# A change to a kernel

A Trainium2 kernel in Tile for eight cores. Each change is traced through the code before it is run; then its result is given, and at the end why.

## The inputs

From the reference program:

~~~python
kernel_name = 'mk_adaln_d1_jaxref_r8_784c1a'
~~~

The reference program's inputs, by name, type and shape, before any split over the cores:

~~~text
L0_attn_x: bfloat16 [4, 512, 128]
L0_attn_Wq: bfloat16 [128, 128]
L0_attn_Wk: bfloat16 [128, 128]
L0_attn_Wv: bfloat16 [128, 128]
L0_attn_Wg: bfloat16 [128, 128]
L0_attn_Wo: bfloat16 [128, 128]
L0_attn_gn_w: bfloat16 [128]
L0_attn_gn_b: bfloat16 [128]
L0_ffn_W1: bfloat16 [8, 128, 256]
L0_ffn_b1: bfloat16 [8, 256]
L0_ffn_W3: bfloat16 [8, 128, 256]
L0_ffn_b3: bfloat16 [8, 256]
L0_ffn_W2: bfloat16 [8, 256, 128]
L0_ffn_b2: bfloat16 [8, 128]
L0_ffn_Wg: bfloat16 [128, 8]
L0_ffn_bg: bfloat16 [8]
L0_ffn_Wf: bfloat16 [128, 128]
L0_ffn_bf: bfloat16 [128]
L0_c: bfloat16 [4, 128]
L0_wmod: bfloat16 [128, 768]
~~~

## The kernel

This version passes the check below.

~~~python
import numpy as np
import ml_dtypes
from concourse import bass, mybir
F32 = mybir.dt.float32
BF16 = mybir.dt.bfloat16
ALU = mybir.AluOpType
ACTF = mybir.ActivationFunctionType
PSUM = bass.MemoryType.PSUM
_BD = ("core_a", "core_b")
def input_shard_spec():
    return {
        "L0_attn_x": (_BD, None, None),
        "L0_c": (_BD, None),
    }
def _tables():
    bf = ml_dtypes.bfloat16
    P = np.arange(128)
    head = P // 8
    d = P % 8
    ident = np.eye(128)
    perm = np.zeros((128, 128))
    for h in range(16):
        for i in range(4):
            perm[h * 8 + i + 4, h * 8 + i] = -1.0
            perm[h * 8 + i, h * 8 + i + 4] = 1.0
    same = (head[:, None] == head[None, :]).astype(np.float64)
    b8 = same / 8.0
    cent = ident - b8
    mean = np.full((128, 128), 1.0 / 128.0)
    causal = (P[:, None] % 32 <= np.arange(32)[None, :]).astype(np.float64)
    smask = (((P % 32) // 8)[:, None] == np.arange(4)[None, :]).astype(np.float64)
    con1 = np.concatenate([ident, perm, cent], axis=1)
    con2 = np.concatenate(
        [np.repeat(smask, 32, axis=1), ident - mean, mean, b8] + [causal] * 8 + [same, same], axis=1
    )
    inv = 1.0 / 10000.0 ** (np.arange(0, 8, 2) / 8.0)
    f = inv[d % 4]
    gam = 1.0 - 2.0 ** (-5.0 - head)
    lg = np.log(gam)
    def tab(t, sign, scale):
        ang = t[None, :] * f[:, None]
        w = np.exp(sign * t[None, :] * lg[:, None]) * scale
        return np.stack([np.cos(ang) * w, np.sin(ang) * w], axis=1)
    t = np.arange(256, dtype=np.float64)
    q = tab(t, 1.0, 8 ** -0.5)
    k = tab(t, -1.0, 1.0)
    rope = np.stack([k, q], axis=1).reshape(128, 1024)
    dyn = np.zeros((2, 128, 768))
    dyn[0, :, 0:128] = ident
    dyn[1, :, 128:256] = ident
    pk = tab(t - 256.0, -1.0, 1.0)
    dyn[1, :, 256:] = pk.transpose(2, 1, 0).reshape(128, 512)
    return con1.astype(bf), con2.astype(bf), rope.astype(bf), dyn.reshape(256, 768).astype(bf)
def kernel(tc, ins, outs):
    nc = tc.nc
    con1_np, con2_np, rope_np, dyn_np = _tables()
    con1_d = nc.inline_tensor(con1_np, name="kcon1")
    con2_d = nc.inline_tensor(con2_np, name="kcon2")
    rope_d = nc.inline_tensor(rope_np, name="krope")
    dyn_d = nc.inline_tensor(dyn_np, name="kdyn")
    with tc.tile_pool(name="wp", bufs=1) as wp, tc.tile_pool(name="pp", bufs=1, space=PSUM) as pp:
        def sb(shape, dt, name, tag=None, bufs=None):
            if tag is None:
                return wp.tile(shape, dt, name=name)
            return wp.tile(shape, dt, name=name, tag=tag, bufs=bufs)
        def bank(i, name, shape=(128, 512)):
            return pp.tile(list(shape), F32, name=name, tag="bank%d" % i)
        V, S, G, T = nc.vector, nc.scalar, nc.gpsimd, nc.tensor
        mm = T.matmul
        with tc.manual_schedule():
            x = sb([128, 2, 2, 128], BF16, "x")
            cT = sb([128, 1], BF16, "cT")
            con1 = sb([128, 384], BF16, "con1")
            wmod = sb([128, 768], BF16, "wmod")
            wk = sb([128, 128], BF16, "wk")
            wq = sb([128, 128], BF16, "wq")
            dyn = sb([128, 768], BF16, "dyn")
            rope = sb([128, 2, 2, 256], BF16, "rope")
            wv = sb([128, 128], BF16, "wv")
            wg = sb([128, 128], BF16, "wg")
            con2 = sb([128, 1024], BF16, "con2")
            ld = nc.sync.dma_start
            ld(out=x[:], in_=ins["L0_attn_x"][0].rearrange("(k p j) d -> p k j d", k=2, j=2))
            ld(out=cT[:], in_=ins["L0_c"].rearrange("o d -> d o"))
            ld(out=wmod[:], in_=ins["L0_wmod"][:, :])
            ld(out=con1[:], in_=con1_d[:, :])
            ld(out=wk[:], in_=ins["L0_attn_Wk"][:, :])
            ld(out=wq[:], in_=ins["L0_attn_Wq"][:, :])
            half = S.partition_id() % 2
            S.dma_start(out=dyn[:], in_=dyn_d[bass.ds(half * 128, 128), :])
            S.preload_act_table_set("natural_log_exp_and_others")
            G.dma_start(out=wv[:], in_=ins["L0_attn_Wv"][:, :])
            G.dma_start(out=wg[:], in_=ins["L0_attn_Wg"][:, :])
            G.dma_start(out=rope[:].rearrange("p a b c -> p (a b c)"), in_=rope_d[:, :])
            G.dma_start(out=con2[:], in_=con2_d[:, :])
            ident, perm, cent = con1[:, 0:128], con1[:, 128:256], con1[:, 256:384]
            sel = [dyn[:, 0:128], dyn[:, 128:256]]
            smask = con2[:, 0:128].rearrange("p (s j) -> p s j", s=4)
            cen2, mean2, b8 = con2[:, 128:256], con2[:, 256:384], con2[:, 384:512]
            emask = con2[:, 512:1024]
            same = con2[:, 768:896]
            wo = sb([128, 128], BF16, "wo")
            gnw = sb([128, 1], BF16, "gnw")
            gnb = sb([128, 1], BF16, "gnb")
            fg = sb([128, 8], BF16, "fg")
            b1 = sb([128, 8, 2], BF16, "b1")
            b3 = sb([128, 8, 2], BF16, "b3")
            bgz = sb([128, 8], BF16, "bgz")
            bf = sb([1, 128], BF16, "bf")
            bfz = sb([128, 128], BF16, "bfz")
            b2 = sb([8, 128], BF16, "b2")
            w1 = sb([128, 8, 256], BF16, "w1")
            w3 = sb([128, 8, 256], BF16, "w3")
            w2 = sb([128, 8, 2, 128], BF16, "w2")
            wf = sb([128, 128], BF16, "wf")
            epsc = sb([128, 1], F32, "epsc")
            onec = sb([128, 1], F32, "onec")
            ones = sb([128, 256], BF16, "ones")
            vblk = sb([128, 8, 4, 4, 8], BF16, "vblk")
            V.memset(ones[:], 1.0)
            V.memset(epsc[:], 1e-5)
            V.memset(onec[:], 1.0)
            V.memset(bgz[:], 0.0)
            V.memset(bfz[:], 0.0)
            V.memset(vblk[:], 0.0)
            ld(out=wo[:], in_=ins["L0_attn_Wo"][:, :])
            ld(out=gnb[:], in_=ins["L0_attn_gn_b"].rearrange("(d o) -> d o", o=1))
            ld(out=gnw[:], in_=ins["L0_attn_gn_w"].rearrange("(d o) -> d o", o=1))
            ld(out=wf[:], in_=ins["L0_ffn_Wf"][:, :])
            ld(out=w3[:], in_=ins["L0_ffn_W3"].rearrange("e d h -> d e h"))
            ld(out=w1[:], in_=ins["L0_ffn_W1"].rearrange("e d h -> d e h"))
            ld(out=b3[:], in_=ins["L0_ffn_b3"].rearrange("e (p b) -> p e b", b=2))
            ld(out=b1[:], in_=ins["L0_ffn_b1"].rearrange("e (p b) -> p e b", b=2))
            ld(out=fg[:], in_=ins["L0_ffn_Wg"][:, :])
            ld(out=bgz[0:1, :], in_=ins["L0_ffn_bg"].rearrange("(o e) -> o e", o=1))
            ld(out=bf[:], in_=ins["L0_ffn_bf"].rearrange("(o d) -> o d", o=1))
            ld(out=w2[:], in_=ins["L0_ffn_W2"].rearrange("e (p b) o -> p e b o", b=2))
            ld(out=b2[:], in_=ins["L0_ffn_b2"][:, :])
            dum = [bank(2, "dum")]
            def keep_warm(n):
                for _ in range(n):
                    mm(dum[0][:, 256:512], ones[:, 0:128], ones[:], start=True, stop=True, skip_group_check=True)
            keep_warm(14)
            cc = sb([128, 1], F32, "cc")
            ce = sb([128, 1], F32, "ce")
            V.tensor_scalar(cc[:], cT[:], -80.0, None, ALU.max)
            S.activation(ce[:], cc[:], ACTF.Exp, scale=-1.0)
            st = sb([128, 4, 6], F32, "st")
            mv = sb([128, 4, 2], F32, "mv")
            x4 = x[:].rearrange("p k j d -> p (k j) d")
            V.bn_stats(st[:, 0, :], x4[:, 0, :])
            V.tensor_scalar(ce[:], ce[:], 1.0, None, ALU.add)
            V.reciprocal(ce[:], ce[:])
            scf = sb([128, 1], F32, "scf")
            sc = sb([128, 2], BF16, "sc")
            V.tensor_tensor(scf[:], cc[:], ce[:], ALU.mult)
            V.tensor_copy(sc[:, 0:1], scf[:])
            V.tensor_tensor(sc[:, 1:2], scf[:], sc[:, 0:1], ALU.subtract)
            for t in range(1, 4):
                V.bn_stats(st[:, t, :], x4[:, t, :])
            for t in range(4):
                V.bn_aggr(mv[:, t, :], st[:, t, :])
            lnv = sb([128, 4], F32, "lnv")
            rs = sb([128, 4], F32, "rs")
            S.activation(lnv[:], mv[:, :, 1], ACTF.Ln, bias=epsc[:])
            S.activation(rs[:], lnv[:], ACTF.Exp, scale=-0.5)
            pmod = bank(0, "pmod")
            for i, j in ((0, 0), (1, 1), (2, 3), (3, 4), (8, 2)):
                for k in range(2):
                    mm(pmod[:, i:i + 1], wmod[:, j * 128:(j + 1) * 128], sc[:, k:k + 1], start=(k == 0), stop=(k == 1))
            for k in range(2):
                mm(
                    pmod[:, 9:137], sc[:, k:k + 1].to_broadcast([128, 128]), wmod[:, 640:768],
                    start=(k == 0), stop=(k == 1),
                )
            pw1 = bank(1, "pw1")
            mm(pw1[:, 0:256], wk[:], con1[:, 0:256], start=True, stop=True)
            mm(pw1[:, 256:512], wq[:], con1[:, 0:256], start=True, stop=True)
            kqT = sb([128, 2, 2, 128], BF16, "kqT")
            S.copy(kqT[:].rearrange("p a r d -> p (a r d)"), pw1[:])
            pw2 = dum[0] = bank(2, "pw2")
            mm(pw2[:, 0:128], wv[:], cent, start=True, stop=True)
            mm(pw2[:, 128:256], wg[:], ident, start=True, stop=True)
            vgT = sb([128, 2, 128], BF16, "vgT")
            mod = sb([128, 4], F32, "mod")
            V.tensor_copy(mod[:], pmod[:, 0:4])
            modv = mod[:].rearrange("p (a b) -> p a b", b=2)[:, :, 1]
            V.tensor_scalar(modv, modv, 1.0, None, ALU.add)
            xn = sb([128, 2, 2, 128], BF16, "xn")
            xn4 = xn[:].rearrange("p k j d -> p (k j) d")
            for t in range(4):
                V.tensor_scalar(
                    xn4[:, t, :], x4[:, t, :], mv[:, t, 0:1], rs[:, t:t + 1], ALU.subtract, ALU.mult
                )
            S.copy(vgT[:].rearrange("p a d -> p (a d)"), pw2[:, 0:256])
            keep_warm(6)
            pxt = bank(3, "pxt")
            pxp = bank(6, "pxp")
            for j in range(2):
                mm(pxp[:, 128 * j:128 + 128 * j], xn[:, 0, j, :], ident, start=True, stop=True)
            pxm = pxt[:, 0:256].rearrange("d (p j) -> d j p", j=2)
            for j in range(2):
                for k in range(2):
                    mm(pxm[:, j, :], xn[:, k, j, :], sel[k], start=(k == 0), stop=(k == 1))
            hm = sb([128, 256], BF16, "hm")
            hp = sb([128, 2, 128], BF16, "hp")
            V.tensor_scalar(hm[:], pxt[:, 0:256], mod[:, 1:2], mod[:, 0:1], ALU.mult, ALU.add)
            S.activation(
                hp[:].rearrange("p j k -> p (j k)"), pxp[:, 0:256], ACTF.Identity,
                bias=mod[:, 0:1], scale=mod[:, 1:2],
            )
            gabs = sb([128, 129], F32, "gabs")
            gsgn = sb([128, 129], F32, "gsgn")
            gr = sb([128, 129], F32, "gr")
            xc = sb([128, 4, 128], BF16, "xc")
            for t in range(4):
                G.tensor_scalar(xc[:, t, :], x4[:, t, :], mv[:, t, 0:1], None, ALU.subtract)
            pk = bank(4, "pk")
            pq = bank(5, "pq")
            for r in range(2):
                mm(pk[:, r * 256:r * 256 + 256], kqT[:, 0, r, :], hm[:], start=True, stop=True)
            for r in range(2):
                mm(pq[:, r * 256:r * 256 + 256], kqT[:, 1, r, :], hm[:], start=True, stop=True)
            keep_warm(0)
            pkp = bank(6, "pkp")
            for j in range(2):
                mm(
                    pkp[:, j * 256:j * 256 + 256], hp[:, j, :], kqT[:, 0].rearrange("p r d -> p (r d)"),
                    start=True, stop=True,
                )
            pv = bank(7, "pv")
            for j in range(2):
                mm(pv[:, 256 + j * 128:384 + j * 128], hp[:, j, :], vgT[:, 0, :], start=True, stop=True)
            for t in range(2):
                mm(pv[:, t * 128:t * 128 + 128], hm[:, t * 128:t * 128 + 128], vgT[:, 0, :], start=True, stop=True)
            pvr = bank(1, "pvr")
            wvs = vgT[:, 0, :].rearrange("p (g s e) -> p g s e", g=4, s=4)
            for c in range(8):
                for s in range(4):
                    mm(
                        pvr[32 * s:32 * s + 32, 32 * c:32 * c + 32], hm[:, 32 * c:32 * c + 32], wvs[:, :, s, :],
                        start=True, stop=True,
                    )
            pgt = dum[0] = bank(2, "pgt")
            mm(pgt[:, 0:256], vgT[:, 1, :], hm[:], start=True, stop=True)
            km = sb([128, 2, 256], BF16, "km")
            kr = sb([128, 256], BF16, "kr")
            kz = sb([128, 8, 4, 32], BF16, "kz")
            qs = sb([128, 2, 256], BF16, "qs")
            qm = sb([128, 2, 256], BF16, "qm")
            qr = sb([128, 256], BF16, "qr")
            S.copy(qs[:].rearrange("p a b -> p (a b)"), pq[:])
            V.tensor_tensor(km[:].rearrange("p a b -> p (a b)"), pk[:], rope[:, 0].rearrange("p a b -> p (a b)"), ALU.mult)
            V.tensor_tensor(kr[:], km[:, 0, :], km[:, 1, :], ALU.add)
            V.tensor_tensor(
                kz[:],
                kr[:].rearrange("p (c j) -> p c j", c=8).unsqueeze(2).to_broadcast([128, 8, 4, 32]),
                smask.unsqueeze(1).to_broadcast([128, 8, 4, 32]),
                ALU.mult,
            )
            G.tensor_tensor(qm[:], qs[:], rope[:, 1], ALU.mult)
            V.tensor_tensor(qr[:], qm[:, 0, :], qm[:, 1, :], ALU.add)
            gcl = sb([128, 256], F32, "gcl")
            V.tensor_scalar(gcl[:], pgt[:, 0:256], -80.0, None, ALU.max)
            S.activation(gabs[:], pmod[:, 8:137], ACTF.Abs, scale=2.0)
            V.tensor_scalar(gsgn[:], pmod[:, 8:137], 0.0, 0.5, ALU.is_ge, ALU.subtract)
            V.scalar_tensor_tensor(gr[:], gabs[:], 0.5, gsgn[:], ALU.max, ALU.mult)
            wog = sb([128, 128], BF16, "wog")
            G.tensor_scalar(wog[:], wo[:], gr[:, 0:1], None, ALU.mult)
            kp = sb([128, 2, 2, 128], BF16, "kp")
            V.tensor_tensor(kp[:].rearrange("p j r d -> p (j r d)"), pkp[:], dyn[:, 256:768], ALU.mult)
            vt = sb([128, 4, 128], BF16, "vt")
            S.copy(vt[:].rearrange("p t d -> p (t d)"), pv[:])
            pkt = pp.tile([128, 2, 128], BF16, name="pkt", tag="bank0")
            for t in range(2):
                T.transpose(pkt[:, t, :], kr[:, t * 128:(t + 1) * 128], ident)
            kt = sb([128, 2, 128], BF16, "kt")
            S.copy(kt[:], pkt[:])
            for s in range(4):
                r = slice(32 * s, 32 * s + 32)
                S.copy(vblk[r, :, :, s, :], pvr[r, 0:256].rearrange("p (c g e) -> p c g e", c=8, g=4))
            sg = sb([128, 256], F32, "sg")
            S.activation(sg[:], gcl[:], ACTF.Exp, scale=-1.0)
            S.activation(sg[:], sg[:], ACTF.Ln, bias=onec[:])
            S.activation(sg[:], sg[:], ACTF.Exp, scale=-1.0)
            psc = [bank(i, "psc%d" % g) for g, i in enumerate((3, 4, 5, 0))]
            for c in range(8):
                for g in range(4):
                    r = slice(32 * g, 32 * g + 32)
                    cs = slice(32 * c, 32 * c + 32)
                    mm(psc[g][:, cs], kz[r, c].rearrange("p s j -> p (s j)"), qr[r, cs], start=True, stop=True)
            for t in range(2):
                for g in range(4):
                    r = slice(32 * g, 32 * g + 32)
                    if t == 1 and g == 3:
                        continue
                    mm(psc[g][:, 256 + t * 128:384 + t * 128], kt[r, t, :], vt[r, t, :], start=True, stop=True)
            pst = bank(7, "pst")
            n = 0
            for j in range(2):
                for r in range(2):
                    mm(pst[:, 0:128], kp[:, j, r, :], vt[:, 2 + j, :], start=(n == 0), stop=(n == 3))
                    n += 1
            pwo = bank(1, "pwo")
            mm(pwo[:, 0:128], wog[:], ident, start=True, stop=True)
            mm(pwo[:, 128:256], wog[:], cen2, start=True, stop=True)
            woL = sb([128, 2, 128], BF16, "woL")
            gate = sb([128, 256], F32, "gate")
            G.tensor_tensor(gate[:], gcl[:], sg[:], ALU.mult)
            gnbf = sb([128, 1], F32, "gnbf")
            gbz = sb([128, 256], BF16, "gbz")
            G.tensor_copy(gnbf[:], gnb[:])
            G.tensor_scalar(gbz[:], gate[:], gnbf[:], None, ALU.mult)
            at = sb([128, 4, 512], BF16, "at")
            sts = sb([128, 128], BF16, "sts")
            ats3 = sb([128, 384], BF16, "ats3")
            ats2 = sb([128, 512], BF16, "ats2")
            V.tensor_tensor(at[:, 0, :], psc[0][:], emask, ALU.mult)
            S.copy(ats3[:], psc[3][:, 0:384])
            G.tensor_tensor(at[:, 3, 0:384], ats3[:], emask[:, 0:384], ALU.mult)
            S.copy(ats2[:], psc[2][:])
            V.tensor_tensor(at[:, 1, :], psc[1][:], emask, ALU.mult)
            V.tensor_tensor(sts[:], pst[:, 0:128], same, ALU.mult)
            V.tensor_tensor(at[:, 2, :], ats2[:], emask, ALU.mult)
            S.copy(woL[:].rearrange("p a d -> p (a d)"), pwo[:, 0:256])
            pob = bank(6, "po")
            po = pob[:, 0:256]
            mm(po, sts[:], qr[:], start=True, stop=False, skip_group_check=True)
            for g in range(4):
                for t in range(2):
                    lo = t * 128 + g * 32 + 32
                    if lo < 256:
                        mm(
                            po[:, lo:256], at[:, g, 256 + t * 128:384 + t * 128], qr[:, lo:256],
                            start=False, stop=False, skip_group_check=True,
                        )
                r = slice(32 * g, 32 * g + 32)
                for c in range(8):
                    cs = slice(32 * c, 32 * c + 32)
                    mm(
                        po[r, cs], vblk[:, c, g].rearrange("p s e -> p (s e)"), at[:, g, cs],
                        start=False, stop=(g == 3), skip_group_check=True,
                    )
            sq = sb([128, 256], BF16, "sq")
            S.activation(sq[:], po, ACTF.Square)
            az = sb([128, 256], BF16, "az")
            V.scalar_tensor_tensor(az[:], po, gnw[:], gate[:], ALU.mult, ALU.mult)
            pvar = bank(7, "pvar")
            keep_warm(2)
            mm(pvar[:, 0:256], b8, sq[:], start=True, stop=True)
            lv = sb([128, 256], F32, "lv")
            rz = sb([128, 256], BF16, "rz")
            S.activation(lv[:], pvar[:, 0:256], ACTF.Ln, bias=epsc[:])
            S.activation(rz[:], lv[:], ACTF.Exp, scale=-0.5)
            z = sb([128, 256], BF16, "z")
            V.tensor_tensor(z[:], az[:], rz[:], ALU.mult)
            wfg = sb([128, 128], BF16, "wfg")
            b3f = sb([128, 8, 2], F32, "b3f")
            b1f = sb([128, 8, 2], F32, "b1f")
            G.tensor_tensor(wfg[:], wf[:], gr[:, 1:129], ALU.mult)
            G.tensor_tensor(bfz[0:1, :], bf[:], gr[0:1, 1:129], ALU.mult)
            G.tensor_copy(b3f[:], b3[:])
            G.tensor_copy(b1f[:], b1[:])
            keep_warm(4)
            pxc = bank(1, "pxc")
            xcv = pxc[:, 0:256].rearrange("d (p j) -> d j p", j=2)
            pfb = bank(7, "pf")
            pf = pfb[:, 0:256].rearrange("p (j d) -> p j d", j=2)
            for j in range(2):
                for k in range(2):
                    mm(
                        xcv[:, j, :], xc[:, 2 * k + j, :], sel[k],
                        start=(j == 0 and k == 0), stop=False, skip_group_check=True,
                    )
            mm(pxc[:, 0:256], woL[:, 1, :], gbz[:], start=False, stop=False, skip_group_check=True)
            mm(pxc[:, 0:256], woL[:, 1, :], z[:], start=False, stop=True, skip_group_check=True)
            sq2 = sb([128, 256], BF16, "sq2")
            S.activation(sq2[:], pxc[:, 0:256], ACTF.Square)
            ax = sb([128, 256], BF16, "ax")
            V.tensor_scalar(ax[:], pxc[:, 0:256], mod[:, 3:4], None, ALU.mult)
            pv2 = dum[0] = bank(2, "pv2")
            mm(pv2[:, 0:256], mean2, sq2[:], start=True, stop=True)
            keep_warm(6)
            l2 = sb([128, 256], F32, "l2")
            r2 = sb([128, 256], BF16, "r2")
            S.activation(l2[:], pv2[:, 0:256], ACTF.Ln, bias=epsc[:])
            S.activation(r2[:], l2[:], ACTF.Exp, scale=-0.5)
            S.preload_act_table_set("silu_and_others")
            h2 = sb([128, 256], BF16, "h2")
            V.tensor_tensor(h2[:], ax[:], r2[:], ALU.mult)
            V.tensor_scalar(h2[:], h2[:], mod[:, 2:3], None, ALU.add)
            for j in range(2):
                for k in range(2):
                    mm(pf[:, j, :], sel[k], x[:, k, j, :], start=(j == 0 and k == 0), stop=False, skip_group_check=True)
            for j in range(2):
                mm(pf[:, j, :], gbz[:, j::2], woL[:, 0, :], start=False, stop=False, skip_group_check=True)
                mm(pf[:, j, :], z[:, j::2], woL[:, 0, :], start=False, stop=False, skip_group_check=True)
                mm(pf[:, j, :], ones[:, 0:128], bfz[:], start=False, stop=False, skip_group_check=True)
            w1v = w1[:].rearrange("p e (h b) -> p e b h", b=2)
            w3v = w3[:].rearrange("p e (h b) -> p e b h", b=2)
            pmx = bank(0, "pmx")
            p1s, p3s, h3s, us, hss = {}, {}, {}, {}, {}
            def up(e):
                p3 = p3s[e] = bank(3 + 2 * (e % 2), "p3")
                p1 = p1s[e] = bank(4 + 2 * (e % 2), "p1")
                for b in range(2):
                    bs = slice(b * 256, b * 256 + 256)
                    mm(p3[:, bs], w3v[:, e, b, :], h2[:], start=True, stop=True)
                for b in range(2):
                    bs = slice(b * 256, b * 256 + 256)
                    mm(p1[:, bs], w1v[:, e, b, :], h2[:], start=True, stop=True)
            def h3copy(e):
                h3 = h3s[e] = sb([128, 2, 256], BF16, "h3", tag="h3", bufs=3)
                for b in range(2):
                    S.activation(
                        h3[:, b, :], p3s[e][:, b * 256:b * 256 + 256], ACTF.Identity, bias=b3f[:, e, b:b + 1]
                    )
            def umul(e):
                u = us[e] = sb([128, 2, 256], BF16, "u", tag="u", bufs=3)
                for b in range(2):
                    V.scalar_tensor_tensor(
                        u[:, b, :], p1s[e][:, b * 256:b * 256 + 256], b1f[:, e, b:b + 1], h3s[e][:, b, :],
                        ALU.add, ALU.mult,
                    )
            def act(e):
                hs = hss[e] = sb([128, 2, 256], BF16, "hs", tag="hs", bufs=3)
                S.activation(hs[:], us[e][:], ACTF.Silu)
            ess, pes = {}, {}
            def down(e):
                if e % 2 == 0:
                    pes[e // 2] = bank(1 + (e // 2) % 2, "pe")
                pe = pes[e // 2][:].rearrange("p (e j d) -> p e j d", e=2, j=2)
                for j in range(2):
                    for b in range(2):
                        mm(pe[:, e % 2, j, :], hss[e][:, b, j::2], w2[:, e, b, :], start=(b == 0), stop=(b == 1))
            def evac(i):
                es = ess[i] = sb([128, 2, 2, 128], BF16, "es", tag="es", bufs=2)
                ef = es[:].rearrange("p e j d -> p (e j d)")
                if i == 3:
                    S.copy(ef[:, 0:256], pes[i][:, 0:256])
                    V.tensor_copy(ef[:, 256:512], pes[i][:, 256:512])
                else:
                    V.tensor_copy(ef, pes[i][:])
            dgs = {}
            def diag(i):
                dg = dgs[i] = sb([128, 2, 2, 128], BF16, "dg", tag="dg", bufs=4)
                for j in range(2):
                    G.tensor_tensor(
                        dg[:, :, j, :],
                        wgt[:, j, 2 * i:2 * i + 2].unsqueeze(2).to_broadcast([128, 2, 128]),
                        ident.unsqueeze(1).to_broadcast([128, 2, 128]),
                        ALU.mult,
                    )
            def mix(i):
                for e in range(2):
                    for j in range(2):
                        mm(
                            pmx[:, j * 128:j * 128 + 128], ess[i][:, e, j, :], dgs[i][:, e, j, :],
                            start=False, stop=(i == 3 and e == 1), skip_group_check=True,
                        )
            up(0)
            pl = pfb[:, 256:272].rearrange("p (j e) -> p j e", j=2)
            for j in range(2):
                mm(pl[:, j, :], h2[:, j::2], fg[:], start=False, stop=False, skip_group_check=True)
                mm(pl[:, j, :], ones[:, 0:128], bgz[:], start=False, stop=True, skip_group_check=True)
            h3copy(0)
            mx = sb([128, 2, 8], F32, "mx")
            dl = sb([128, 2, 8], F32, "dl")
            keep = sb([128, 2, 8], F32, "keep")
            for j in range(2):
                V.max(mx[:, j, :], pl[:, j, :])
            V.tensor_tensor(dl[:], pl, mx[:, :, 0:1].to_broadcast([128, 2, 8]), ALU.subtract)
            V.tensor_tensor(keep[:], pl, mx[:, :, 1:2].to_broadcast([128, 2, 8]), ALU.is_ge)
            umul(0)
            up(1)
            th = sb([128, 2, 8], F32, "th")
            S.activation(th[:], dl[:], ACTF.Tanh, scale=0.5)
            h3copy(1)
            act(0)
            umul(1)
            den = sb([128, 2, 8], F32, "den")
            ee = sb([128, 2, 8], F32, "ee")
            ssum = sb([128, 2], F32, "ssum")
            V.tensor_scalar(den[:], th[:], -1.0, 1.0, ALU.mult, ALU.add)
            V.reciprocal(den[:], den[:])
            V.scalar_tensor_tensor(ee[:], th[:], 1.0, den[:], ALU.add, ALU.mult)
            V.reduce_sum(ssum[:], ee[:], axis=mybir.AxisListType.X)
            V.reciprocal(ssum[:], ssum[:])
            wgt = sb([128, 2, 8], BF16, "wgt")
            for j in range(2):
                V.scalar_tensor_tensor(
                    wgt[:, j, :], ee[:, j, :], ssum[:, j:j + 1], keep[:, j, :], ALU.mult, ALU.mult
                )
            for i in range(4):
                diag(i)
            down(0)
            up(2)
            h3copy(2)
            act(1)
            umul(2)
            pwt = pmx[0:8, 256:512]
            for j in range(2):
                mm(pwt[:, j * 128:j * 128 + 128], wgt[:, j, :], ident, start=(j == 0), stop=True, skip_group_check=True)
            wT = sb([8, 256], BF16, "wT")
            V.tensor_copy(wT[:], pwt)
            down(1)
            evac(0)
            up(3)
            mm(pmx[:, 0:256], b2[:], wT[:], start=False, stop=False, skip_group_check=True)
            for e in range(2, 8):
                if e < 7:
                    h3copy(e + 1)
                act(e)
                if e < 7:
                    umul(e + 1)
                down(e)
                if e % 2 == 1:
                    evac(e // 2)
                    if e < 7:
                        mix(e // 2 - 1)
                if e + 2 < 8:
                    up(e + 2)
            mix(2)
            mix(3)
            mxs = sb([128, 256], BF16, "mxs")
            yo = sb([128, 256], BF16, "yo")
            S.copy(mxs[:, 0:128], pmx[:, 0:128])
            V.tensor_copy(mxs[:, 128:256], pmx[:, 128:256])
            for j in range(2):
                mm(pf[:, j, :], mxs[:, j * 128:j * 128 + 128], wfg[:], start=False, stop=True, skip_group_check=True)
            S.copy(yo[:, 0:128], pfb[:, 0:128])
            V.tensor_copy(yo[:, 128:256], pfb[:, 128:256])
        every = sb([128, 8, 256], BF16, "every")
        with tc.collective(replica_groups=[list(range(8))], shared_outs=[every[:]], sems=1) as cc_:
            (recv,) = cc_.sems
            inc = cc_.remote_dma_broadcast_einops(every[:], yo[:], remote_sem=recv, repeat="R p f -> S p R f")
            cc_.wait_inc(recv, inc, acquire=[every[:]])
        ov = outs[0].rearrange("b (h p j) d -> p (b h) (j d)", h=2, j=2)
        nc.sync.dma_start(out=ov, in_=every[:])
~~~

## The check

Each version is built for the chip and then run in the instruction-level simulator with its race detector on. The run must end, and the outputs must be finite and agree with the reference within bounds. A version can fail by a data race, a semaphore race, a deadlock, NaN or inf, wrong values, a read of memory that it has not written, or a refusal by the build. The simulator fills memory that was never written with NaN and refuses most reads of bytes that still belong to an earlier tile. Tile gives a tile its slot at its first write; tiles of one tag take their slots in the order in which the code first writes them, while other ready work may be reordered; a deadlock over slots is found when the kernel is built.

## Change 1, to the kernel above

~~~diff
--- before.py
+++ after.py
@@ -139,27 +139,30 @@
             dum = [bank(2, "dum")]
             def keep_warm(n):
                 for _ in range(n):
-                    mm(dum[0][:, 256:512], ones[:, 0:128], ones[:], start=True, stop=True, skip_group_check=True)
+                    mm(dum[0][:, 0:256], ones[:, 0:128], ones[:], start=True, stop=True, skip_group_check=True)
             keep_warm(14)
             cc = sb([128, 1], F32, "cc")
             ce = sb([128, 1], F32, "ce")
-            V.tensor_scalar(cc[:], cT[:], -80.0, None, ALU.max)
-            S.activation(ce[:], cc[:], ACTF.Exp, scale=-1.0)
+            scf = sb([128, 1], F32, "scf")
+            sc = sb([128, 2], BF16, "sc")
             st = sb([128, 4, 6], F32, "st")
             mv = sb([128, 4, 2], F32, "mv")
             x4 = x[:].rearrange("p k j d -> p (k j) d")
+            V.tensor_scalar(cc[:], cT[:], -80.0, None, ALU.max)
+            S.activation(ce[:], cc[:], ACTF.Exp, scale=-1.0)
             V.bn_stats(st[:, 0, :], x4[:, 0, :])
+            V.bn_stats(st[:, 1, :], x4[:, 1, :])
             V.tensor_scalar(ce[:], ce[:], 1.0, None, ALU.add)
+            V.bn_stats(st[:, 2, :], x4[:, 2, :])
             V.reciprocal(ce[:], ce[:])
-            scf = sb([128, 1], F32, "scf")
-            sc = sb([128, 2], BF16, "sc")
+            V.bn_stats(st[:, 3, :], x4[:, 3, :])
             V.tensor_tensor(scf[:], cc[:], ce[:], ALU.mult)
+            V.bn_aggr(mv[:, 0, :], st[:, 0, :])
+            V.bn_aggr(mv[:, 1, :], st[:, 1, :])
             V.tensor_copy(sc[:, 0:1], scf[:])
+            V.bn_aggr(mv[:, 2, :], st[:, 2, :])
+            V.bn_aggr(mv[:, 3, :], st[:, 3, :])
             V.tensor_tensor(sc[:, 1:2], scf[:], sc[:, 0:1], ALU.subtract)
-            for t in range(1, 4):
-                V.bn_stats(st[:, t, :], x4[:, t, :])
-            for t in range(4):
-                V.bn_aggr(mv[:, t, :], st[:, t, :])
             lnv = sb([128, 4], F32, "lnv")
             rs = sb([128, 4], F32, "rs")
             S.activation(lnv[:], mv[:, :, 1], ACTF.Ln, bias=epsc[:])
@@ -178,7 +181,7 @@
             mm(pw1[:, 256:512], wq[:], con1[:, 0:256], start=True, stop=True)
             kqT = sb([128, 2, 2, 128], BF16, "kqT")
             S.copy(kqT[:].rearrange("p a r d -> p (a r d)"), pw1[:])
-            pw2 = dum[0] = bank(2, "pw2")
+            pw2 = bank(7, "pw2")
             mm(pw2[:, 0:128], wv[:], cent, start=True, stop=True)
             mm(pw2[:, 128:256], wg[:], ident, start=True, stop=True)
             vgT = sb([128, 2, 128], BF16, "vgT")
@@ -193,7 +196,6 @@
                     xn4[:, t, :], x4[:, t, :], mv[:, t, 0:1], rs[:, t:t + 1], ALU.subtract, ALU.mult
                 )
             S.copy(vgT[:].rearrange("p a d -> p (a d)"), pw2[:, 0:256])
-            keep_warm(6)
             pxt = bank(3, "pxt")
             pxp = bank(6, "pxp")
             for j in range(2):
@@ -204,14 +206,17 @@
                     mm(pxm[:, j, :], xn[:, k, j, :], sel[k], start=(k == 0), stop=(k == 1))
             hm = sb([128, 256], BF16, "hm")
             hp = sb([128, 2, 128], BF16, "hp")
+            gabs = sb([128, 129], F32, "gabs")
+            gsgn = sb([128, 129], F32, "gsgn")
+            gr = sb([128, 129], F32, "gr")
+            S.activation(gabs[:], pmod[:, 8:137], ACTF.Abs, scale=2.0)
             V.tensor_scalar(hm[:], pxt[:, 0:256], mod[:, 1:2], mod[:, 0:1], ALU.mult, ALU.add)
             S.activation(
                 hp[:].rearrange("p j k -> p (j k)"), pxp[:, 0:256], ACTF.Identity,
                 bias=mod[:, 0:1], scale=mod[:, 1:2],
             )
-            gabs = sb([128, 129], F32, "gabs")
-            gsgn = sb([128, 129], F32, "gsgn")
-            gr = sb([128, 129], F32, "gr")
+            V.tensor_scalar(gsgn[:], pmod[:, 8:137], 0.0, 0.5, ALU.is_ge, ALU.subtract)
+            keep_warm(4)
             xc = sb([128, 4, 128], BF16, "xc")
             for t in range(4):
                 G.tensor_scalar(xc[:, t, :], x4[:, t, :], mv[:, t, 0:1], None, ALU.subtract)
@@ -241,34 +246,30 @@
                         pvr[32 * s:32 * s + 32, 32 * c:32 * c + 32], hm[:, 32 * c:32 * c + 32], wvs[:, :, s, :],
                         start=True, stop=True,
                     )
-            pgt = dum[0] = bank(2, "pgt")
+            pgt = bank(3, "pgt")
             mm(pgt[:, 0:256], vgT[:, 1, :], hm[:], start=True, stop=True)
             km = sb([128, 2, 256], BF16, "km")
             kr = sb([128, 256], BF16, "kr")
             kz = sb([128, 8, 4, 32], BF16, "kz")
-            qs = sb([128, 2, 256], BF16, "qs")
             qm = sb([128, 2, 256], BF16, "qm")
             qr = sb([128, 256], BF16, "qr")
-            S.copy(qs[:].rearrange("p a b -> p (a b)"), pq[:])
             V.tensor_tensor(km[:].rearrange("p a b -> p (a b)"), pk[:], rope[:, 0].rearrange("p a b -> p (a b)"), ALU.mult)
+            V.tensor_tensor(qm[:].rearrange("p a b -> p (a b)"), pq[:], rope[:, 1].rearrange("p a b -> p (a b)"), ALU.mult)
             V.tensor_tensor(kr[:], km[:, 0, :], km[:, 1, :], ALU.add)
+            V.tensor_tensor(qr[:], qm[:, 0, :], qm[:, 1, :], ALU.add)
             V.tensor_tensor(
                 kz[:],
                 kr[:].rearrange("p (c j) -> p c j", c=8).unsqueeze(2).to_broadcast([128, 8, 4, 32]),
                 smask.unsqueeze(1).to_broadcast([128, 8, 4, 32]),
                 ALU.mult,
             )
-            G.tensor_tensor(qm[:], qs[:], rope[:, 1], ALU.mult)
-            V.tensor_tensor(qr[:], qm[:, 0, :], qm[:, 1, :], ALU.add)
+            kp = sb([128, 2, 2, 128], BF16, "kp")
+            V.tensor_tensor(kp[:].rearrange("p j r d -> p (j r d)"), pkp[:], dyn[:, 256:768], ALU.mult)
             gcl = sb([128, 256], F32, "gcl")
             V.tensor_scalar(gcl[:], pgt[:, 0:256], -80.0, None, ALU.max)
-            S.activation(gabs[:], pmod[:, 8:137], ACTF.Abs, scale=2.0)
-            V.tensor_scalar(gsgn[:], pmod[:, 8:137], 0.0, 0.5, ALU.is_ge, ALU.subtract)
             V.scalar_tensor_tensor(gr[:], gabs[:], 0.5, gsgn[:], ALU.max, ALU.mult)
             wog = sb([128, 128], BF16, "wog")
             G.tensor_scalar(wog[:], wo[:], gr[:, 0:1], None, ALU.mult)
-            kp = sb([128, 2, 2, 128], BF16, "kp")
-            V.tensor_tensor(kp[:].rearrange("p j r d -> p (j r d)"), pkp[:], dyn[:, 256:768], ALU.mult)
             vt = sb([128, 4, 128], BF16, "vt")
             S.copy(vt[:].rearrange("p t d -> p (t d)"), pv[:])
             pkt = pp.tile([128, 2, 128], BF16, name="pkt", tag="bank0")
@@ -279,11 +280,7 @@
             for s in range(4):
                 r = slice(32 * s, 32 * s + 32)
                 S.copy(vblk[r, :, :, s, :], pvr[r, 0:256].rearrange("p (c g e) -> p c g e", c=8, g=4))
-            sg = sb([128, 256], F32, "sg")
-            S.activation(sg[:], gcl[:], ACTF.Exp, scale=-1.0)
-            S.activation(sg[:], sg[:], ACTF.Ln, bias=onec[:])
-            S.activation(sg[:], sg[:], ACTF.Exp, scale=-1.0)
-            psc = [bank(i, "psc%d" % g) for g, i in enumerate((3, 4, 5, 0))]
+            psc = [bank(i, "psc%d" % g) for g, i in enumerate((3, 4, 5, 7))]
             for c in range(8):
                 for g in range(4):
                     r = slice(32 * g, 32 * g + 32)
@@ -295,7 +292,7 @@
                     if t == 1 and g == 3:
                         continue
                     mm(psc[g][:, 256 + t * 128:384 + t * 128], kt[r, t, :], vt[r, t, :], start=True, stop=True)
-            pst = bank(7, "pst")
+            pst = bank(0, "pst")
             n = 0
             for j in range(2):
                 for r in range(2):
@@ -305,12 +302,6 @@
             mm(pwo[:, 0:128], wog[:], ident, start=True, stop=True)
             mm(pwo[:, 128:256], wog[:], cen2, start=True, stop=True)
             woL = sb([128, 2, 128], BF16, "woL")
-            gate = sb([128, 256], F32, "gate")
-            G.tensor_tensor(gate[:], gcl[:], sg[:], ALU.mult)
-            gnbf = sb([128, 1], F32, "gnbf")
-            gbz = sb([128, 256], BF16, "gbz")
-            G.tensor_copy(gnbf[:], gnb[:])
-            G.tensor_scalar(gbz[:], gate[:], gnbf[:], None, ALU.mult)
             at = sb([128, 4, 512], BF16, "at")
             sts = sb([128, 128], BF16, "sts")
             ats3 = sb([128, 384], BF16, "ats3")
@@ -322,7 +313,20 @@
             V.tensor_tensor(at[:, 1, :], psc[1][:], emask, ALU.mult)
             V.tensor_tensor(sts[:], pst[:, 0:128], same, ALU.mult)
             V.tensor_tensor(at[:, 2, :], ats2[:], emask, ALU.mult)
+            sg = sb([128, 256], F32, "sg")
+            S.activation(sg[:], gcl[:], ACTF.Exp, scale=-1.0)
+            S.activation(sg[:], sg[:], ACTF.Ln, bias=onec[:])
+            S.activation(sg[:], sg[:], ACTF.Exp, scale=-1.0)
             S.copy(woL[:].rearrange("p a d -> p (a d)"), pwo[:, 0:256])
+            b3f = sb([128, 8, 2], F32, "b3f")
+            b1f = sb([128, 8, 2], F32, "b1f")
+            G.tensor_copy(b3f[:], b3[:])
+            G.tensor_copy(b1f[:], b1[:])
+            gate = sb([128, 256], F32, "gate")
+            G.tensor_tensor(gate[:], gcl[:], sg[:], ALU.mult)
+            gnbf = sb([128, 1], F32, "gnbf")
+            gbz = sb([128, 256], BF16, "gbz")
+            G.tensor_copy(gnbf[:], gnb[:])
             pob = bank(6, "po")
             po = pob[:, 0:256]
             mm(po, sts[:], qr[:], start=True, stop=False, skip_group_check=True)
@@ -345,22 +349,19 @@
             S.activation(sq[:], po, ACTF.Square)
             az = sb([128, 256], BF16, "az")
             V.scalar_tensor_tensor(az[:], po, gnw[:], gate[:], ALU.mult, ALU.mult)
-            pvar = bank(7, "pvar")
+            pvar = bank(0, "pvar")
             keep_warm(2)
             mm(pvar[:, 0:256], b8, sq[:], start=True, stop=True)
             lv = sb([128, 256], F32, "lv")
             rz = sb([128, 256], BF16, "rz")
             S.activation(lv[:], pvar[:, 0:256], ACTF.Ln, bias=epsc[:])
             S.activation(rz[:], lv[:], ACTF.Exp, scale=-0.5)
+            S.activation(gbz[:], gate[:], ACTF.Copy, scale=gnbf[:])
             z = sb([128, 256], BF16, "z")
             V.tensor_tensor(z[:], az[:], rz[:], ALU.mult)
             wfg = sb([128, 128], BF16, "wfg")
-            b3f = sb([128, 8, 2], F32, "b3f")
-            b1f = sb([128, 8, 2], F32, "b1f")
             G.tensor_tensor(wfg[:], wf[:], gr[:, 1:129], ALU.mult)
             G.tensor_tensor(bfz[0:1, :], bf[:], gr[0:1, 1:129], ALU.mult)
-            G.tensor_copy(b3f[:], b3[:])
-            G.tensor_copy(b1f[:], b1[:])
             keep_warm(4)
             pxc = bank(1, "pxc")
             xcv = pxc[:, 0:256].rearrange("d (p j) -> d j p", j=2)
@@ -372,13 +373,13 @@
                         xcv[:, j, :], xc[:, 2 * k + j, :], sel[k],
                         start=(j == 0 and k == 0), stop=False, skip_group_check=True,
                     )
-            mm(pxc[:, 0:256], woL[:, 1, :], gbz[:], start=False, stop=False, skip_group_check=True)
-            mm(pxc[:, 0:256], woL[:, 1, :], z[:], start=False, stop=True, skip_group_check=True)
+            mm(pxc[:, 0:256], woL[:, 1, :], z[:], start=False, stop=False, skip_group_check=True)
+            mm(pxc[:, 0:256], woL[:, 1, :], gbz[:], start=False, stop=True, skip_group_check=True)
             sq2 = sb([128, 256], BF16, "sq2")
             S.activation(sq2[:], pxc[:, 0:256], ACTF.Square)
             ax = sb([128, 256], BF16, "ax")
             V.tensor_scalar(ax[:], pxc[:, 0:256], mod[:, 3:4], None, ALU.mult)
-            pv2 = dum[0] = bank(2, "pv2")
+            pv2 = bank(6, "pv2")
             mm(pv2[:, 0:256], mean2, sq2[:], start=True, stop=True)
             keep_warm(6)
             l2 = sb([128, 256], F32, "l2")
@@ -412,12 +413,16 @@
             def h3copy(e):
                 h3 = h3s[e] = sb([128, 2, 256], BF16, "h3", tag="h3", bufs=3)
                 for b in range(2):
-                    S.activation(
-                        h3[:, b, :], p3s[e][:, b * 256:b * 256 + 256], ACTF.Identity, bias=b3f[:, e, b:b + 1]
-                    )
-            def umul(e):
-                u = us[e] = sb([128, 2, 256], BF16, "u", tag="u", bufs=3)
-                for b in range(2):
+                    pb = p3s[e][:, b * 256:b * 256 + 256]
+                    if e == 0:
+                        V.tensor_scalar(h3[:, b, :], pb, b3f[:, e, b:b + 1], None, ALU.add)
+                    else:
+                        S.activation(h3[:, b, :], pb, ACTF.Identity, bias=b3f[:, e, b:b + 1])
+            def umul(e, bs=(0, 1)):
+                if 0 in bs:
+                    us[e] = sb([128, 2, 256], BF16, "u", tag="u", bufs=3)
+                u = us[e]
+                for b in bs:
                     V.scalar_tensor_tensor(
                         u[:, b, :], p1s[e][:, b * 256:b * 256 + 256], b1f[:, e, b:b + 1], h3s[e][:, b, :],
                         ALU.add, ALU.mult,
@@ -429,18 +434,23 @@
             def down(e):
                 if e % 2 == 0:
                     pes[e // 2] = bank(1 + (e // 2) % 2, "pe")
-                pe = pes[e // 2][:].rearrange("p (e j d) -> p e j d", e=2, j=2)
+                if e == 7:
+                    pes[4] = bank(3, "pe")
+                pe = (pes[4] if e == 7 else pes[e // 2])[:].rearrange("p (e j d) -> p e j d", e=2, j=2)
                 for j in range(2):
                     for b in range(2):
                         mm(pe[:, e % 2, j, :], hss[e][:, b, j::2], w2[:, e, b, :], start=(b == 0), stop=(b == 1))
             def evac(i):
-                es = ess[i] = sb([128, 2, 2, 128], BF16, "es", tag="es", bufs=2)
+                es = ess[i] = sb([128, 2, 2, 128], BF16, "es", tag="es", bufs=4)
                 ef = es[:].rearrange("p e j d -> p (e j d)")
-                if i == 3:
-                    S.copy(ef[:, 0:256], pes[i][:, 0:256])
-                    V.tensor_copy(ef[:, 256:512], pes[i][:, 256:512])
+                if i == 1:
+                    S.copy(ef, pes[i][:])
+                elif i < 3:
+                    V.tensor_copy(ef, pes[i][:])
                 else:
-                    V.tensor_copy(ef, pes[i][:])
+                    V.tensor_copy(ef[:, 0:256], pes[3][:, 0:256])
+            def evac_last():
+                S.copy(ess[3][:, 1].rearrange("p j d -> p (j d)"), pes[4][:, 256:512])
             dgs = {}
             def diag(i):
                 dg = dgs[i] = sb([128, 2, 2, 128], BF16, "dg", tag="dg", bufs=4)
@@ -451,85 +461,105 @@
                         ident.unsqueeze(1).to_broadcast([128, 2, 128]),
                         ALU.mult,
                     )
-            def mix(i):
-                for e in range(2):
+            def mix(i, es=(0, 1)):
+                for e in es:
                     for j in range(2):
                         mm(
                             pmx[:, j * 128:j * 128 + 128], ess[i][:, e, j, :], dgs[i][:, e, j, :],
                             start=False, stop=(i == 3 and e == 1), skip_group_check=True,
                         )
+            mx = sb([128, 2, 8], F32, "mx")
+            dl = sb([128, 2, 8], F32, "dl")
+            keep = sb([128, 2, 8], F32, "keep")
+            th = sb([128, 2, 8], F32, "th")
+            den = sb([128, 2, 8], F32, "den")
+            ee = sb([128, 2, 8], F32, "ee")
+            ssum = sb([128, 2], F32, "ssum")
+            wgt = sb([128, 2, 8], BF16, "wgt")
+            wT = sb([8, 256], BF16, "wT")
+            pwt = pmx[0:8, 256:512]
             up(0)
+            up(1)
             pl = pfb[:, 256:272].rearrange("p (j e) -> p j e", j=2)
             for j in range(2):
                 mm(pl[:, j, :], h2[:, j::2], fg[:], start=False, stop=False, skip_group_check=True)
                 mm(pl[:, j, :], ones[:, 0:128], bgz[:], start=False, stop=True, skip_group_check=True)
             h3copy(0)
-            mx = sb([128, 2, 8], F32, "mx")
-            dl = sb([128, 2, 8], F32, "dl")
-            keep = sb([128, 2, 8], F32, "keep")
+            h3copy(1)
+            umul(0)
+            up(2)
             for j in range(2):
                 V.max(mx[:, j, :], pl[:, j, :])
+            act(0)
             V.tensor_tensor(dl[:], pl, mx[:, :, 0:1].to_broadcast([128, 2, 8]), ALU.subtract)
             V.tensor_tensor(keep[:], pl, mx[:, :, 1:2].to_broadcast([128, 2, 8]), ALU.is_ge)
-            umul(0)
-            up(1)
-            th = sb([128, 2, 8], F32, "th")
+            umul(1)
+            down(0)
             S.activation(th[:], dl[:], ACTF.Tanh, scale=0.5)
-            h3copy(1)
-            act(0)
-            umul(1)
-            den = sb([128, 2, 8], F32, "den")
-            ee = sb([128, 2, 8], F32, "ee")
-            ssum = sb([128, 2], F32, "ssum")
+            h3copy(2)
+            act(1)
+            up(3)
+            down(1)
             V.tensor_scalar(den[:], th[:], -1.0, 1.0, ALU.mult, ALU.add)
+            umul(2, (0,))
             V.reciprocal(den[:], den[:])
+            umul(2, (1,))
             V.scalar_tensor_tensor(ee[:], th[:], 1.0, den[:], ALU.add, ALU.mult)
+            evac(0)
             V.reduce_sum(ssum[:], ee[:], axis=mybir.AxisListType.X)
+            h3copy(3)
+            act(2)
+            up(4)
+            down(2)
+            umul(3, (0,))
             V.reciprocal(ssum[:], ssum[:])
-            wgt = sb([128, 2, 8], BF16, "wgt")
+            umul(3, (1,))
             for j in range(2):
                 V.scalar_tensor_tensor(
                     wgt[:, j, :], ee[:, j, :], ssum[:, j:j + 1], keep[:, j, :], ALU.mult, ALU.mult
                 )
             for i in range(4):
                 diag(i)
-            down(0)
-            up(2)
-            h3copy(2)
-            act(1)
-            umul(2)
-            pwt = pmx[0:8, 256:512]
+            h3copy(4)
+            act(3)
+            up(5)
+            down(3)
             for j in range(2):
                 mm(pwt[:, j * 128:j * 128 + 128], wgt[:, j, :], ident, start=(j == 0), stop=True, skip_group_check=True)
-            wT = sb([8, 256], BF16, "wT")
+            umul(4)
             V.tensor_copy(wT[:], pwt)
-            down(1)
-            evac(0)
-            up(3)
-            mm(pmx[:, 0:256], b2[:], wT[:], start=False, stop=False, skip_group_check=True)
-            for e in range(2, 8):
-                if e < 7:
-                    h3copy(e + 1)
-                act(e)
-                if e < 7:
-                    umul(e + 1)
-                down(e)
-                if e % 2 == 1:
-                    evac(e // 2)
-                    if e < 7:
-                        mix(e // 2 - 1)
-                if e + 2 < 8:
-                    up(e + 2)
+            h3copy(5)
+            act(4)
+            evac(1)
+            umul(5)
+            up(6)
+            mm(pmx[:, 0:256], b2[:], wT[:], start=True, stop=False, skip_group_check=True)
+            mix(0)
+            down(4)
+            h3copy(6)
+            act(5)
+            umul(6)
+            up(7)
+            down(5)
+            mix(1)
+            evac(2)
+            h3copy(7)
+            act(6)
+            umul(7)
+            down(6)
             mix(2)
-            mix(3)
+            evac(3)
+            act(7)
+            mix(3, (0,))
+            down(7)
+            evac_last()
+            mix(3, (1,))
             mxs = sb([128, 256], BF16, "mxs")
             yo = sb([128, 256], BF16, "yo")
-            S.copy(mxs[:, 0:128], pmx[:, 0:128])
-            V.tensor_copy(mxs[:, 128:256], pmx[:, 128:256])
+            S.copy(mxs[:], pmx[:, 0:256])
             for j in range(2):
                 mm(pf[:, j, :], mxs[:, j * 128:j * 128 + 128], wfg[:], start=False, stop=True, skip_group_check=True)
-            S.copy(yo[:, 0:128], pfb[:, 0:128])
-            V.tensor_copy(yo[:, 128:256], pfb[:, 128:256])
+            S.copy(yo[:], pfb[:, 0:256])
         every = sb([128, 8, 256], BF16, "every")
         with tc.collective(replica_groups=[list(range(8))], shared_outs=[every[:]], sems=1) as cc_:
             (recv,) = cc_.sems
~~~

### Trace

1. The hunks in the diff's order.
 - `keep_warm` writes `dum[0][:, 0:256]` instead of columns 256:512.
 - Statistics on V are interleaved with the `ce`/`scf`/`sc` chain.
 - `pw2` moves from bank 2 to bank 7 and no longer becomes `dum[0]`; one `keep_warm(6)` is removed.
 - `gabs` and `gsgn` move ahead of `pk`; `keep_warm(4)` is added.
 - `pgt` goes to bank 3. `qs` is removed, V makes `qm` straight from `pq`, and `kp` moves earlier.
 - `psc[3]` goes to bank 7, `pst` and `pvar` to bank 0, `pv2` to bank 6.
 - `sg`, `gate`, `gnbf`, `b3f`, `b1f` move; `gbz` becomes an ACT `Copy` with `scale=gnbf[:]`. The `z` and `gbz` matmuls into `pxc` swap.
 - `h3copy(0)` runs on V; `umul` can run by halves; `down(7)` uses a new tile `pes[4]` in bank 3; `es` gets 4 slots; `evac`/`evac_last`/`mix` are split.
 - The expert pipeline is reordered; the `b2` matmul takes `start=True`; `mxs` and `yo` are each one ACT copy.

2. `dum` and bank 2. `dum` is now the only bank 2 tile until `pe`. Its writes are `keep_warm(14)`, `(4)`, `(0)`, `(2)`, `(4)`, `(6)`, all before `pes[1] = bank(2)` is first written at `down(2)`. Nothing reads `dum`, and columns 0:256 lie inside its 512. No other live tile shares the bank, so its `start=True` clears nobody's bits.

3. Statistics. `st[:, 0..3]` are all written before their `bn_aggr`; the four `mv` rows precede `lnv`. `sc[:, 0:1]` is written before `sc[:, 1:2]` subtracts it. `ce` passes Exp, +1, reciprocal, multiply in that order. The values are unchanged.

4. Does any tile reuse a bank before the previous tile's last reader in code order?
 - Bank 0: `pmod`, `pkt`, `pst`, `pvar`, `pmx`. The last reads of `pmod` are `gabs` and `gsgn`, now before the transposes into `pkt`. `kt` reads `pkt` before `pst`; `sts` reads `pst` before `pvar`; `lv` reads `pvar` before `pmx`.
 - Bank 3: `pxt`, `pgt`, `psc0`, then `p3` of 0, 2, 4, 6, then `pes[4]`. `hm` reads `pxt`, and the `pgt` matmul needs `hm`. `gcl` reads `pgt` before the scores.
 - Bank 6: `pxp`, `pkp`, `po`, `pv2`, then odd `p1`. `sq` and `az` finish `po` before `pv2`; `l2` finishes `pv2` before `up(1)`.
 - Bank 7: `pw2`, `pv`, `psc3`, `pf`. `vgT` reads `pw2` before `pv`; `vt` reads `pv` before the scores; `ats3` reads `psc3` before `pf`.
 Each later first write follows the earlier tile's last access in code, so none of these reuses forms a cycle.

5. `qm`. V takes `pq[:]` (PSUM, 512 fp32) and `rope[:, 1]` flattened to 512 (SBUF). The Trainium skill's page on PSUM allows at most one PSUM tensor input for VectorE; here there is one. `rope[:, 1]` is the q table from `np.stack([k, q], axis=1)`. `qr` follows `qm`. The removed `qs` has no remaining reader.

6. `psc[3]` columns 384:512 are never written (`t == 1 and g == 3` is skipped). Are they read from bank 7? `ats3` takes `psc[3][:, 0:384]`, `at[:, 3, 0:384]` only; the `po` use for t=1, g=3 has `lo = 256` and is skipped. Closed. The four row groups still write four different banks: 3, 4, 5, 7.

7. `gbz` on ACT. `gnbf` is fp32 [128,1] written by `G.tensor_copy(gnbf[:], gnb[:])`; `gate` is written by G from `gcl` and `sg`; both precede the activation. The ScalarE page gives scale as an immediate or a per-partition pointer, with copy in every table set as filler. The product equals the old one. Its first reader is the `pxc` matmul, later. `az` also needs `gate`. `sg` still uses Exp and Ln before `preload_act_table_set("silu_and_others")`.

8. `pxc` flags. The first matmul has `start=True`, the rest accumulate, and the last is now the `gbz` one with `stop=True`. The sum is the same. The order swap leaves `z` written before use.

9. `pmx` bits. Bank 0 last held `pvar`, whose `start=True` matmul left bits set on columns 0:256. Would the accumulation add to stale variance data? The first write is `pwt`, M=8, `start=True` for j=0, clearing quadrant 0 only. Quadrants 1 to 3 keep set bits. The new `mm(pmx[:, 0:256], b2[:], wT[:], start=True, ...)` covers all 128 partitions, clears the bank and overwrites. This also clears the bits of `pwt`, columns 256:512, but `wT` has already copied them out and the `b2` matmul depends on `wT`; data is not erased. j=1 of `pwt` finds clear bits and overwrites. All `mix` calls come after `b2`. The flag closes the suspicion.

10. `pf` and `pl`. In bank 7 `pf` starts with j=0, k=0 `start=True`, clearing the whole bank; j=1, `pl` and the rest overwrite on first touch and add after. Bits left by `psc3` are gone.

11. Pipeline, first trips. `up(0)` banks 3, 4; `up(1)` banks 5, 6; `h3copy(0)`, `h3copy(1)`, `umul(0)`; `up(2)` needs `p3[0]`, `p1[0]`, both read already. `up(3)` follows `h3copy(1)`, `umul(1)`. Middle: `up(4)` follows `h3copy(2)` and both halves of `umul(2)`; `up(5)` follows `umul(3, (1,))`. Last: `up(6)` follows `umul(4)`, `up(7)` follows `umul(5)`.

12. Three-slot tags. `h3copy(3)` reuses the slot of h3[0], read by `umul(0)`; `h3copy(7)` that of h3[4], read by `umul(4)`. `umul(3)` needs `act(0)`; `umul(7)` needs `act(4)`. `act(3)` needs `down(0)`; `act(7)` needs `down(4)`. All earlier in code. `act(2)` comes after both halves of `umul(2)`, `act(3)` after both of `umul(3)`. `us[e]` is made by half 0, so half 1 finds it.

13. Router. `pl` is written before `V.max`; `dl` before `th`; `th` before `den`; `reduce_sum` before `V.reciprocal(ssum[:])`; `wgt` before `diag` and `pwt`. `wgt` and `ident` are bound when `diag` runs.

14. Down and evacuation. `evac(0)` after `down(1)`; `evac(1)` after `down(3)`; `pes[2]` in bank 1 is first written at `down(4)`, after `evac(0)`; `pes[3]` in bank 2 at `down(6)`, after `evac(1)`. Does `evac(3)` read the unwritten half? It takes columns 0:256, and `down(6)` wrote exactly those. `down(7)` writes `pes[4]` at e%2=1, columns 256:512, which `evac_last` reads. Bank 3's `p3[6]` was read by `h3copy(6)`. `mix(3, (0,))` reads `ess[3][:, 0]` after `evac(3)`; `mix(3, (1,))` follows `evac_last`. Four `es` slots mean no reuse.

15. `h3copy(0)` on V has one PSUM input, an fp32 pointer scalar `b3f`, and an SBUF output, which is legal; `b3f` is written earlier by G. `S.copy(mxs[:], pmx[:, 0:256])` and `S.copy(yo[:], pfb[:, 0:256])` cover all 256 columns, after the last `mix` and the `wfg` matmuls. The broadcast still reads a full `yo`.

16. Weighing. No read precedes its write, no bank reuse runs backwards, and all accumulation starts are sound. The riskiest new access is `pmx` on a bank with stale bits, closed by `start=True` on `b2`; a smaller doubt is the builder's acceptance of ACT `Copy` with a pointer scale, which the engine itself takes. The forecast is a pass.

Verdict before the run: it passes the check (chance of passing: 90 in 100).

### Result

The version passed the check.

## Why change 1 passed

A near version read memory that it had not written, or went out of bounds:

~~~text
concourse.bass_interp.WorkerFailure: Worker process crashed during simulation: 1 (exit code 1), 2 (exit code 1), 3 (exit code 1), 4 (exit code 1), 5 (exit code 1), 6 (exit code 1), 7 (exit code 1), 8 (exit code 1)
Worker 1 raised RuntimeError: Attempt to read data for psum tensor pmx_516 (id: 25) accessed memory that's potentially conflicting with
- pvar_460 (line 67, id: 21)
(The other workers' errors are in this exception's `raised`, and on stderr.)
~~~

From that version to this one:

~~~diff
--- before.py
+++ after.py
@@ -534,5 +534,5 @@
             umul(5)
             up(6)
-            mm(pmx[:, 0:256], b2[:], wT[:], start=False, stop=False, skip_group_check=True)
+            mm(pmx[:, 0:256], b2[:], wT[:], start=True, stop=False, skip_group_check=True)
             mix(0)
             down(4)
~~~

Bank 0 is the weak place. `pvar` moved there, and its `start=True` matmul writes columns 0:256 on all 128 partitions, leaving those columns' written-bits set. `pmx` takes the bank next. Its first write, `pwt`, has M=8: by the Trainium skill's PSUM page its flag clears the bank in quadrant 0 only. On the other three quadrants the bits of columns 0:256 stay set, so a `b2` matmul with `start=False` would add to the old variances. `start=True` on that matmul clears the whole bank and overwrites; `wT` has copied `pwt` out by then, and every `mix` follows.

The near version differs only in that flag, and its message names both tiles: `pmx_516` reading memory conflicting with `pvar_460`.

In the kernel before the change `start=False` was safe because bank 0 previously held `psc[3]`. Its last matmul was `start=True` on columns 256:384, which cleared the bits of 0:256 on all quadrants, so `b2` overwrote. The rule comes from the PSUM page; the simulator's refusal agrees. On a chip the near version would likely give wrong sums without an error (not run).

The trace in hindsight. The forecast was right. Step 9 decided it: it asked whether the accumulation would add to "stale variance data", found that the M=8 write clears quadrant 0 only, and closed the question with `start=True` on `b2`. The near version's message confirms that mechanism. Recounted: slot 1 of `h3` serves experts 1, 4 and 7; `down(2)` is the first use of bank 2 by `pe`; t=1, g=3 gives `lo = 256`. Step 4 leaves out bank 1, whose order `pw1`, `pvr`, `pwo`, `pxc`, `pe` also holds. The result settles step 16's doubt about ACT `Copy` with a pointer scale: the build and simulator accept it.

To carry over. When a change moves tiles between PSUM banks, work out for each accumulating matmul without a start flag which written-bits the bank's previous tile left, per quadrant and column. A small-M start matmul clears only the quadrants it writes.
